# A change to a kernel

A Trainium2 kernel in raw Bass. Each change is traced through the code before it is run; then its result is given, and at the end why.

## The inputs

The reference program's inputs, by name, type and shape:

~~~text
x: float32 [8, 128, 256]
ctx_512: float32 [8, 128, 64]
L0_attn_in_proj_w: float32 [1024, 256]
L0_attn_conv_w: float32 [512, 4]
L0_attn_x_proj_w: float32 [160, 512]
L0_attn_dt_proj_w: float32 [512, 128]
L0_attn_dt_proj_b: float32 [512]
L0_attn_A_log: float32 [512, 16]
L0_attn_D: float32 [512]
L0_attn_out_proj_w: float32 [256, 512]
L0_xattn_Wq: float32 [2048, 256]
L0_xattn_w_kc_q: float32 [16, 128, 192]
L0_xattn_w_kc_kv: float32 [16, 128, 64]
L0_xattn_W_qr: float32 [16, 192, 64]
L0_xattn_W_kr: float32 [16, 64, 64]
L0_xattn_Wo: float32 [256, 2048]
L0_ffn_w_up: float32 [512, 256]
L0_ffn_w_down: float32 [256, 512]
~~~

## The kernel

This version passes the check below. Parts that the changes do not touch are left out, as marked.

~~~python
from contextlib import ExitStack
import numpy as np
import concourse.bass as bass
from concourse import mybir
F32 = mybir.dt.float32
BF16 = mybir.dt.bfloat16
ALU = mybir.AluOpType
ACT = mybir.ActivationFunctionType
AX = mybir.AxisListType
P = 128
T = 8
DM = 256
DI = 512
NST = 16
CONV = 4
RANK = 128
NH = 16
DQ = 192
HQ = DQ // 2
DC = 64
FF = 512
TOK = T * P
KM = DM // P
CI = DI // P
# ... lines 25 to 29 left out
MRING = 2 * (DM + DQ)
BEHIND = 3
PE_SIDE = (4, 8, 12, 15)
ACT_SIDE = (11, 15, NST + 2, NST + 6)
G = 4
HG = NH // G
QC = HG * HQ // P
# ... lines 37 to 43 left out
def need(eng, sem, count):
    if isinstance(count, int) and count <= 0:
        return
# ... lines 47 to 53 stand in the diff
        def sem(name):
# ... lines 55 to 61 stand in the diff
        wupq = sb("wupq", [P, KM, FF], BF16)
        wdnq = sb("wdnq", [P, FF // P, DM], BF16)
        kvT = sb("kvT", [P, T, P])
        kv_rows = sb("kv_rows", [P, T, DC])
        x1T = sb("x1T", [P, KM, TOK])
# ... lines 67 to 79 left out
        mring = sb("mring", [P, 2, MRING])
        dsk_s = sb("dsk_s", [P, CI])
        rkv_s = sb("rkv_s", [P, 2, DC])
        small = sb("small", [P, 64])
# ... lines 84 to 88 left out
        sums = small[:, 28:36].rearrange("p (b h) -> p b h", b=2)
        rsum = small[:, 36:40]
        qmax, qinv, deq = small[:, 40:41], small[:, 41:42], small[:, 43:44]
        qmax2, qinv2, deq2 = small[:, 44:45], small[:, 45:46], small[:, 47:48]
# ... lines 93 to 102 stand in the diff
        wqr_s = mw_flat[0:DC, 0:3072]
        wkr_s = mw_flat[0:DC, 3072:4096]
        kvdup = mw_flat[:, 5120:6144].rearrange("p (t n) -> p t n", t=T)
        U = reg_b[:, 0:4096].rearrange("p (c n) -> p c n", c=CI)
# ... lines 107 to 119 stand in the diff
        bcT = x_t[:, :]
        diag_d = ud_t[:, :].rearrange("p (c n) -> p c n", c=CI)
        wup_raw, wdn_raw = kvT[:, :, :].rearrange("p t n -> p (t n)"), hc[:, 2:4, :].rearrange("p s d -> p (s d)")
# ... lines 123 to 138 left out
        rq = carve(1536).rearrange("p (b a c n) -> p b a c n", b=2, a=2, c=QC)
        qk = carve(512).rearrange("p (b i n) -> p b i n", b=2, i=2)
        prob = carve(1024).rearrange("p (b h n) -> p b h n", b=2, h=HG)
        probT = carve(1024).rearrange("p (b h n) -> p b h n", b=2, h=HG)
        kv_step = carve(64)
        kvT_step = carve(P)
        ctxT = carve(1024).rearrange("p (i n) -> p i n", i=NH // 2)
        x1r = carve(256)
        xpre2 = carve(256)
# ... lines 148 to 150 left out
        hr = carve(512)
        hT = carve(512).rearrange("p (k n) -> p k n", k=FF // P)
        x3 = carve(256)
# ... lines 154 to 160 stand in the diff
        dve_free = sem("dve_free")
        tap3 = sem("tap3"); conv_s = sem("conv_s"); conv_a = sem("conv_a"); silu_s = sem("silu_s")
        abs_s = sem("abs_s"); exp_s = sem("exp_s"); ae_s = sem("ae_s"); a_out = sem("a_out")
# ... lines 164 to 174 stand in the diff
        y2_s = sem("y2_s")
        op_s = sem("op_s"); ln1 = sem("ln1"); rs1 = sem("rs1"); x1_s = sem("x1_s")
        x1Tm = sem("x1Tm"); x1Te = sem("x1Te"); x1_out = sem("x1_out")
        ld_rope = sem("ld_rope"); ld_had = sem("ld_had"); ld_wdn = sem("ld_wdn")
        xa_s = sem("xa_s"); ropem = sem("ropem"); radd = sem("radd"); qmm = sem("qmm")
        qev = sem("qev"); smm = sem("smm"); mx = sem("mx"); pexp = sem("pexp"); ptm = sem("ptm")
        pte = sem("pte"); cxm = sem("cxm"); rcp = sem("rcp")
        nrm = sem("nrm"); kvs_s = sem("kvs_s"); kts_s = sem("kts_s"); cte = sem("cte")
        st_x1 = sem("st_x1"); om = sem("om"); ln2 = sem("ln2"); rs2 = sem("rs2"); x2_s = sem("x2_s")
        t5m = sem("t5m"); t5e = sem("t5e"); t6m = sem("t6m"); q1c = sem("q1c"); q1_s = sem("q1_s")
        t7m = sem("t7m"); t7e = sem("t7e"); t8m = sem("t8m"); relu_s = sem("relu_s"); sq_s = sem("sq_s")
        t9m = sem("t9m"); t9e = sem("t9e"); t10m = sem("t10m"); q2c = sem("q2c"); q2_s = sem("q2_s")
        t11m = sem("t11m"); t11e = sem("t11e"); xr_s = sem("xr_s")
        t12m = sem("t12m"); ln3 = sem("ln3"); rs3 = sem("rs3")
        x3_s = sem("x3_s"); out_s = sem("out_s"); deq_s = sem("deq_s")
        lev_s = sem("lev_s"); lev2_s = sem("lev2_s"); xh_s = sem("xh_s")
        def row(kind, *cs):
            return [(kind, c) for c in cs]
        jobs = row("XA", *range(CI)) + row("XB", *range(CI)) + row("DTR", 0) + row("DT", 0, 1) + row("FF", 0)
        jobs += row("DTR", 1) + row("DT", 2, 3) + row("BC", 0) + row("BCT", 0) + row("UD", 0, 1) + row("Z", 0, 1)
# ... lines 195 to 203 stand in the diff
        for kind, c in jobs:
            if kind == "XA":
                continue
            who = "act" if kind in by_act else "dve"
            tally[who] += 1
            freed[(kind, c)] = (who, tally[who])
        before = {}
# ... lines 211 to 214 left out
        def pair(job):
            return ps[:, 2 * slot_of[job]:2 * slot_of[job] + 2, :]
        def flat(job):
# ... lines 218 to 225 stand in the diff
            sp.dma_start(wx_s, wx).then_inc(ld["wx"], 16)
            sp.dma_start(xT[:, :, 0:512], x_fm[:, :, 0:512]).then_inc(ld["xT"], 16)
            sp.dma_start(a_c, a_log.rearrange("n d -> (n d)").rearrange("(p j) -> p j", p=P)).then_inc(ld["alog"], 16)
            sp.dma_start(xT[:, :, 512:TOK], x_fm[:, :, 512:TOK]).then_inc(ld["xT2"], 16)
            sp.dma_start(convw_s[:, :, :], conv_w).then_inc(ld["convw"], 16)
            sp.dma_start(wz_s, wz).then_inc(ld["wz"], 16)
            sp.dma_start(ident[:, :], ident_c).then_inc(ld["consts"], 16)
            sp.dma_start(dsk_s[:, :], d_skip).then_inc(ld["dsk"], 16)
            sp.dma_start(wxp_s, w_xp).then_inc(ld["xp"], 16)
            sp.dma_start(wdt_s, w_dt).then_inc(ld["xp"], 16)
            sp.dma_start(wup_raw, w_up).then_inc(ld["ffw"], 16)
            sp.dma_start(wdn_raw, w_dn).then_inc(ld["ffw"], 16)
            sp.wait_ge(ae_s, 1)
            sp.dma_start(a_dram.rearrange("n d -> (n d)").rearrange("(p j) -> p j", p=P), a_c).then_inc(a_out, 16)
            sp.dma_start(bdt_bc, b_dt.partition_broadcast(P)).then_inc(ld["bdt"], 16)
            sp.dma_start(ctx_s, ctx_kv).then_inc(ld["ctx"], 16)
            sp.dma_start(rkv_s[:, :, :], rope_kv).then_inc(ld["ctx"], 16)
# ... lines 243 to 247 left out
            sp.dma_start(w_out_s[:, :, :], w_out).then_inc(ld["wout"], 16)
            sp.dma_start(wo_s, w_o).then_inc(ld["wo"], 16)
            sp.dma_start(kckv_s, w_kckv).then_inc(ld["wo"], 16)
            def store_gates(p):
                sp.wait_ge(act_free, freed[("Z", p)][1])
                sp.dma_start(zs_dram[:, :, p * P:(p + 1) * P].rearrange("t d b -> d t b"),
                             zs_st[:, p % 2, :].rearrange("p (t b) -> p t b", t=T)).then_inc(z_out[p % 2], 16)
            def store_skip(p):
                sp.wait_ge(act_free, freed[("UD", p)][1])
# ... lines 257 to 269 stand in the diff
            store_gates(1)
            store_skip(2)
            store_skip(3)
            load_m(0)
# ... lines 274 to 276 left out
            sp.wait_ge(pe_job, pos[("UD", T // 2 - 1)] + 1)
            def stage(t):
                need(sp, udm, t)
                sp.dma_start(ud_t[:, :], ud_dram[t]).then_inc(st_u, 16)
                need(sp, y2_s, t)
                if t == 0:
                    store_gates(2)
                    store_gates(3)
                    for o in z_out:
                        sp.wait_ge(o, 16 * (CI // 2))
                sp.dma_start(zs_t[:, :], zs_dram[t]).then_inc(st_z, 16)
                need(sp, op_s, t)
                sp.dma_start(x_t[:, :].rearrange("p (k n) -> p k n", k=KM), x_tiles[t]).then_inc(st_x, 16)
            def store_x1(t):
# ... lines 291 to 310 stand in the diff
            sp.dma_start(reg_a[:, 0:1536], rope_q).then_inc(ld_rope, 16)
            sp.dma_start(had_s, had).then_inc(ld_had, 16)
            sp.dma_start(wdn_again, w_dn).then_inc(ld_wdn, 16)
            store_x1(T - 1)
            sp.wait_ge(x1_out, 16 * T)
            def stage_x1(t):
# ... lines 317 to 319 left out
                sp.dma_start(x1r, x1_dram[t]).then_inc(st_x1, 16)
# ... lines 321 to 330 left out
        def _(pe):
            def mm(o, l, r, start=True, stop=True):
                return pe.matmul(o, l, r, start=start, stop=stop)
            waited = set()
            def once(s, n):
                if (s.name, n) not in waited:
                    waited.add((s.name, n))
                    pe.wait_ge(s, n)
            for j, job in enumerate(jobs):
                kind, c = job
# ... lines 341 to 345 left out
                if kind in ("XA", "XB"):
                    half = int(kind == "XB")
# ... lines 348 to 369 left out
                elif kind == "DTR":
                    once(ld["xp"], 32)
                    for k in range(CI):
                        pe.wait_ge(silu_s, CI * c + k + 1)
# ... lines 374 to 389 left out
                elif kind == "TU":
                    once(ld["consts"], 16)
                    for i in range(2):
                        t = 2 * c + i
                        for k in range(CI):
                            last = pe.transpose(o[:, i, k * P:(k + 1) * P], U[:, k, t * P:(t + 1) * P], ident[:, :])
# ... lines 396 to 401 stand in the diff
                need(pe, side_e, j - 1)
                if kind == "KV":
                    once(kv_ready, 2)
                    for i in range(T // 2):
                        last = pe.transpose(o[:, i * P:(i + 1) * P], kvdup[:, c * (T // 2) + i, :], ident[:, :])
                elif kind == "P":
                    once(ld["wo"], 32)
                    for i in range(2):
                        for e in range(2):
                            h = 2 * (2 * c + i) + e
                            last = mm(o[e * DC:(e + 1) * DC, i * DM:(i + 1) * DM],
# ... lines 413 to 431 stand in the diff
                return pe.matmul(o, src, ident[:, :], start=start, stop=stop, is_transpose=True,
                                 skip_group_check=True)
            def skip_sum(t):
                need(pe, y2_s, t)
# ... lines 436 to 461 left out
            pe.wait_ge(ld["wout"], 16)
# ... lines 463 to 472 left out
            pe.wait_ge(side_e, len(side))
            def project(t, g):
                k = G * t + g
                if g == 0:
                    pe.wait_ge(x1Te, t + 1)
# ... lines 478 to 502 stand in the diff
                need(pe, pexp, k)
                if g == 0:
                    pe.wait_ge(kts_s, t + 1)
                for i in range(2):
                    for e in range(2):
# ... lines 508 to 524 stand in the diff
                        last = mm(context_of[e * DC:(e + 1) * DC, i * P:(i + 1) * P], kv_step,
                                  probT[:, g % 2, 2 * i + e, :])
                last.then_inc(cxm, 1)
            tail = ps[:, 6, :]
            tail16 = tail.bitcast(BF16)
            def merge_heads(t):
# ... lines 531 to 537 stand in the diff
                    pe.wait_ge(xh_s, t + 1)
                    need(pe, ln3, 4 * t - 3)
                    for k in range(KM):
# ... lines 541 to 579 left out
            def slots(t, proj, merge, ff, lag=True, scan_end=False):
                for g in range(G):
                    k = G * t + g
                    places = [{0: 7, 2: 8}, {0: 9, 2: 10}, {2: 11, 4: 12}, {0: 5, 2: 6}][g]
                    def ffn_at(place):
                        if place in places and (merge if g == 3 else ff):
                            ffn(t - 1 if g == 3 else t - 2, places[place])
# ... lines 587 to 595 left out
                    latents = (lag or g >= 1) and (proj or g < 1)
                    weights = (lag or g >= 2) and (proj or g < 2)
                    if latents:
# ... lines 599 to 613 stand in the diff
            pe.wait_ge(ld_had, 16)
            slots(1, True, True, False)
            with pe.Fori(2, T) as t:
# ... lines 617 to 629 stand in the diff
            merge_heads(T - 1)
            ffn(T - 2, 11)
            ffn(T - 2, 12)
# ... lines 633 to 635 left out
        def _(act):
            def take(job):
                act.wait_ge(pe_job, pos[job] + 1)
            act.wait_ge(ld["alog"], 16)
            act.activation(a_c, a_c, ACT.Exp).then_inc(ae_s, 1)
            act.wait_ge(cst, 1)
            act.activation(spare, neghalf, ACT.Silu).then_inc(act_passed, 1)
            act.wait_ge(ld["convw"], 16)
            def half_of(v, half):
                return v[:, half * 512:(half + 1) * 512]
            def last_tap(c, half):
                take(("XB" if half else "XA", c))
                act.activation(half_of(U[:, c, :], half), half_of(flat(("XA", c)), half), ACT.Copy,
                               scale=convw_s[:, c, CONV - 1:CONV]).then_inc(tap3, 1)
# ... lines 650 to 656 left out
            def gates(p):
# ... lines 658 to 660 left out
                act.activation(zs_st[:, p % 2, :], flat(("Z", p)), ACT.Silu).then_inc(act_free, 1)
            def low_rank(half):
                take(("DTR", half))
                act.activation(half_of(dtr, half), half_of(flat(("DTR", half)), half), ACT.Copy).then_inc(act_free, 1)
# ... lines 665 to 683 left out
            def squares_of(p):
# ... lines 685 to 689 left out
                act.activation(e, e, ACT.Exp, scale=-1.0).then_inc(exp_s, 1)
# ... lines 691 to 697 left out
            def skips(p):
# ... lines 699 to 701 left out
                act.activation(ud_st[:, p % 2, :], flat(("UD", p)), ACT.Copy).then_inc(act_free, 1)
            def decay(t, n):
                act.wait_ge(arg_s, AG * (t - 1) + n // SA + 1)
                need(act, h_s, NST * (t - 1) + n + 1 - RING)
                if t == 1 and n == 0:
                    act.wait_ge(act_free, freed[("Z", CI - 1)][1])
                if t == 1 and n == 2:
                    act.wait_ge(dve_free, freed[("TU", T // 2 - 2)][1])
                act.activation(ps[:, n % RING, :], dA[:, n // SA % RING, n % SA, :], ACT.Exp,
                               scale=-1.0).then_inc(da_s, 1)
            def weigh(t, n):
                act.wait_ge(h_s, NST * (t - 1) + n + 1)
                need(act, y_s, NST * (t - 1) + n + 2 - WRING)
                s = NST + n
                act.activation(hc[:, (n + 1) % WRING, :], H[:, n, :], ACT.Copy,
                               scale=bc[:, t, s:s + 1]).then_inc(hc_s, 1)
# ... lines 718 to 731 left out
            act.activation(hc[:, 0, :], du_r[:, 0, :], ACT.Copy, scale=cb0).then_inc(hc_s, 1)
            def take_x1(t):
# ... lines 734 to 745 stand in the diff
                act.wait_ge(side_m, j + 1)
                if kind == "KV":
                    if c == 0:
                        act.wait_ge(ffq, 1)
                    last = act.activation(kvT[:, c * (T // 2):(c + 1) * (T // 2), :].rearrange("p t n -> p (t n)"), o,
                                          ACT.Copy)
# ... lines 752 to 768 stand in the diff
                    decay(t, n)
                    if n >= BEHIND:
# ... lines 771 to 775 left out
                    if carried and NST + n in ACT_SIDE:
                        take_side(per_step * (t - 2) + ACT_SIDE.index(NST + n))
                take_x1(t - 1)
            for t in range(1, T):
# ... lines 780 to 792 stand in the diff
                for h in range(HG):
                    last = act.activation(prob[:, g % 2, h, :], scores_of[:, h % 2, h // 2, :], ACT.Exp,
                                          bias=negm[:, g % 2, h:h + 1], accum_out=sums[:, g % 2, h:h + 1])
                last.then_inc(pexp, 1)
# ... lines 797 to 803 stand in the diff
                    need(act, om, t)
                act.activation(ctxT[:, 2 * g:2 * g + 2, :].rearrange("p i n -> p (i n)"), context_of,
                               ACT.Copy).then_inc(cte, 1)
            tail = ps[:, 6, :]
            tail16 = tail.bitcast(BF16)
            def ffn(t, step):
                if step == 5:
                    act.wait_ge(t5m, t + 1)
                    act.activation(x2T.rearrange("p k n -> p (k n)"), tail[:, 0:256], ACT.Copy).then_inc(t5e, 1)
                elif step == 9:
                    act.wait_ge(t9m, t + 1)
                    act.activation(hT.rearrange("p k n -> p (k n)"), tail, ACT.Copy).then_inc(t9e, 1)
                elif step == 7:
                    act.wait_ge(t7m, t + 1)
                    act.activation(qT16[:, 0:KM, :].rearrange("p k n -> p (k n)"), tail16[:, 0:256],
                                   ACT.Copy).then_inc(t7e, 1)
                elif step == 8:
                    act.wait_ge(t8m, t + 1)
                    act.wait_ge(deq_s, 2 * t + 1)
                    act.activation(hr, tail, ACT.Relu, scale=deq).then_inc(relu_s, 1)
                    act.wait_ge(relu_s, t + 1)
                    act.activation(hr, hr, ACT.Square).then_inc(sq_s, 1)
                elif step == 11:
                    act.wait_ge(t11m, t + 1)
                    act.activation(qT16.rearrange("p k n -> p (k n)"), tail16[:, 0:512], ACT.Copy).then_inc(t11e, 1)
            def slots(t, proj, merge, ff, lag=True):
                for g in range(G):
                    k = G * t + g
                    if ff and g == 1:
                        ffn(t - 2, 9)
                    if ff and g == 0:
# ... lines 835 to 844 stand in the diff
                        ffn(t - 2, 11)
                    if (lag or g >= 2) and (proj or g < 2):
# ... lines 847 to 865 left out
                ffn(T - 1, step)
        @block.gpsimd
        def _(pool):
            for i, (a, _) in enumerate(LOG1P):
                pool.memset(shift[:, i:i + 1], -a)
            pool.memset(neghalf, -0.5).then_inc(cst, 1)
            pool.memset(ones[:, :], 1.0).then_inc(cst, 1)
            pool.wait_ge(ld["consts"], 16)
            pool.tensor_copy(identb[:, :], ident[:, :]).then_inc(cst, 1)
            pool.wait_ge(ld["dsk"], 16)
            for c in range(CI):
                pool.tensor_scalar(diag_d[:, c, :], ident[:, :], dsk_s[:, c:c + 1], None, ALU.mult).then_inc(diagd_s, 1)
            pool.wait_ge(ld["ctx"], 32)
# ... lines 879 to 884 left out
            pool.tensor_tensor(v[:, :, hd:DC], ctx_s[:, :, 0:hd],
                               rkv_s[:, 1:2, hd:DC].to_broadcast([P, T, hd]), ALU.mult).then_inc(kvp, 1)
            pool.wait_ge(kvp, 3)
            pool.tensor_tensor(kv_rows[:, :, :], kv_rows[:, :, :], v, ALU.add).then_inc(kvp, 1)
            pool.wait_ge(kvp, 4)
            for e in range(2):
                pool.tensor_copy(kvdup[:, :, e * DC:(e + 1) * DC], kv_rows[:, :, :]).then_inc(kv_ready, 1)
            def arg(t, g):
# ... lines 893 to 895 left out
                pool.sem_inc(pool_passed, 1)
# ... lines 897 to 912 left out
            def rope_sum(k, g):
                pool.wait_ge(ropem, k + 1)
                need(pool, qmm, k - 1)
                pool.tensor_tensor(rq[:, g % 2].rearrange("p a c n -> p (a c n)"),
                                   pc[:, g % 2].rearrange("p a c n -> p (a c n)"),
                                   psn[:, g % 2].rearrange("p a c n -> p (a c n)"), ALU.add).then_inc(radd, 1)
            def keep_x2(t):
                pool.wait_ge(x2_s, t + 1)
                need(pool, ln3, 4 * t - 3)
                pool.sem_inc(pool_passed, 1)
                pool.tensor_copy(x2, x2_new).then_inc(xr_s, 1)
            def step_kv(t):
                need(pool, cxm, G * t)
                pool.sem_inc(pool_passed, 1)
                pool.tensor_copy(kv_step, kv_rows[:, bass.ds(t, 1), :].rearrange("p t d -> p (t d)")).then_inc(kvs_s, 1)
            def step_kT(t):
                if isinstance(t, int) and t == 0:
                    pool.wait_ge(side_e, side_pos[("KV", 1)] + 1)
                need(pool, smm, G * t)
                pool.sem_inc(pool_passed, 1)
                pool.tensor_copy(kvT_step, kvT[:, bass.ds(t, 1), :].rearrange("p t n -> p (t n)")).then_inc(kts_s, 1)
# ... lines 934 to 952 left out
            slots(T + 1, False, False, True)
        @block.vector
# ... lines 955 to 960 stand in the diff
                    dve.wait_ge(tap3, CI * half + c + 1)
                    take(("XB" if half else "XA", c))
                    xin = flat(("XA", c))
                    for back in range(1, CONV):
                        lag = back * P
                        lo, hi = (512, TOK) if half else (lag, 512)
# ... lines 967 to 973 left out
                        else:
                            ins.then_inc(dve_free if half else conv_a, 1)
            dve.wait_ge(ld["ffw"], 32)
            dve.tensor_reduce(fsum[:, 0:1], wup_raw, AX.X, ALU.add, apply_absolute_value=True).then_inc(ffs, 1)
            dve.tensor_reduce(fsum[:, 1:2], wdn_raw, AX.X, ALU.add, apply_absolute_value=True).then_inc(ffs, 1)
# ... lines 979 to 985 left out
            def ternary(i, raw, dst):
# ... lines 987 to 989 left out
                dve.tensor_scalar(raw, raw, 1.0, ROUND, ALU.min, ALU.add).then_inc(ffs, 1)
                dve.wait_ge(ffs, n + 2)
                dve.tensor_scalar(dst.rearrange("p k n -> p (k n)"), raw, -ROUND, None, ALU.add).then_inc(ffq, 1)
            def biased(p):
                take(("DT", p))
                dve.tensor_tensor(delta_r[:, 2 * p:2 * p + 2, :], pair(("DT", p)),
                                  bdt_bc.to_broadcast([P, 2, DI]), ALU.add).then_inc(dve_free, 1)
            def step_pair(buf, p):
                return buf[:, 2 * p:2 * p + 2, :].rearrange("p t d -> p (t d)")
            def softplus(p):
                acc = squares[0]
                e = E[:, p % 2, :]
                for i, (_, b) in enumerate(LOG1P):
                    dve.wait_ge(sqr_s, len(LOG1P) * p + i + 1)
                    if i == 0:
                        dve.tensor_scalar(acc, acc, b * b, LOG1P_LEAD, ALU.add, ALU.mult).then_inc(soft_s, 1)
# ... lines 1006 to 1067 left out
            def center(chain, start, xin, st, ag, ve):
# ... lines 1069 to 1073 left out
                dve.tensor_scalar(ve, ag[:, 1:2], LN_EPS, None, ALU.add).then_inc(chain, 1)
# ... lines 1075 to 1114 left out
                                  ALU.mult).then_inc(nrm, 1)
            tail = ps[:, 6, :]
            def norm2(t):
# ... lines 1118 to 1124 stand in the diff
                need(dve, xr_s, t)
                dve.tensor_scalar(x2_new, xpre2, aggr2[:, 0:1], rstd2, ALU.subtract, ALU.mult).then_inc(x2_s, 1)
                dve.wait_ge(x2_s, t + 1)
                need(dve, t5m, t)
                dve.tensor_tensor(xh[:, 0:P], x2_new[:, 0:P], x2_new[:, P:DM], ALU.add)
                dve.tensor_tensor(xh[:, P:DM], x2_new[:, 0:P], x2_new[:, P:DM], ALU.subtract).then_inc(xh_s, 1)
            def quantize(t, n, src, m, inv, de, w, chain, done):
                root = float(np.sqrt(n))
                dve.tensor_reduce(m, src, AX.X, ALU.max, apply_absolute_value=True).then_inc(chain, 1)
# ... lines 1134 to 1139 left out
                dve.tensor_scalar(qf[:, 0:n], src, inv, -QB, ALU.mult, ALU.max).then_inc(chain, 1)
                dve.wait_ge(chain, 5 * t + 4)
                dve.tensor_scalar(qf[:, 0:n], qf[:, 0:n], QB, ROUND, ALU.min, ALU.add).then_inc(chain, 1)
                dve.wait_ge(chain, 5 * t + 5)
                dve.tensor_scalar(qb16[:, 0:n], qf[:, 0:n], -ROUND, None, ALU.add).then_inc(done, 1)
            def ffn(t, step, normed=None):
                if step == 9:
                    dve.wait_ge(sq_s, t + 1)
                    rows = hr.rearrange("p (a b n) -> p a b n", a=2, b=2)
                    mid = qf.rearrange("p (a b n) -> p a b n", a=2, b=2)
                    dve.tensor_tensor(mid[:, 0], rows[:, 0], rows[:, 1], ALU.add)
                    dve.tensor_tensor(mid[:, 1], rows[:, 0], rows[:, 1], ALU.subtract).then_inc(lev_s, 1)
                    dve.wait_ge(lev_s, t + 1)
                    dve.tensor_tensor(rows[:, :, 0], mid[:, :, 0], mid[:, :, 1], ALU.add)
                    dve.tensor_tensor(rows[:, :, 1], mid[:, :, 0], mid[:, :, 1], ALU.subtract).then_inc(lev2_s, 1)
# ... lines 1155 to 1160 left out
                else:
# ... lines 1162 to 1165 left out
                    dve.scalar_tensor_tensor(xpre2, tail[:, 0:DM], deq2, x2, ALU.mult, ALU.add).then_inc(ln3, 1)
# ... lines 1167 to 1225 left out
    return (np.repeat(np.sin(f), 2, axis=-1).astype(np.float32),
            np.repeat(np.cos(f), 2, axis=-1).astype(np.float32))
def _hadamard(n):
# ... lines 1229 to 1231 left out
    return h.astype(np.float32)
def _tiles(a):
    k, n = a.shape
# ... lines 1235 to 1241 stand in the diff
    sk, ck = _rope_tables(P, DC)
    sk = np.concatenate([-sk[:, :DC // 2], sk[:, DC // 2:]], 1)
    return {
        "ident_c": np.eye(P, dtype=np.float32),
# ... lines 1246 to 1252 stand in the diff
    from concourse.bass_utils import run_bass_kernel_spmd
    a = {k: np.asarray(v) for k, v in inputs.items()}
    c = np.ascontiguousarray
# ... lines 1256 to 1261 stand in the diff
        "wx": _tiles(w_in[:DI].T),
        "wz": _tiles(w_in[DI:].T),
        "conv_w": _tiles(a["L0_attn_conv_w"]),
        "w_xp": _tiles(a["L0_attn_x_proj_w"].T),
        "w_dt": c(a["L0_attn_dt_proj_w"].T),
        "b_dt": c(a["L0_attn_dt_proj_b"]),
        "a_log": c(a["L0_attn_A_log"].T),
# ... lines 1269 to 1276 stand in the diff
        "ctx_kv": c(a["ctx_512"].transpose(1, 0, 2)),
        "w_up": c(_tiles(a["L0_ffn_w_up"].T).reshape(P, -1)),
        "w_dn": c(_tiles(a["L0_ffn_w_down"].T).reshape(P, -1)),
# ... lines 1280 to 1286 left out
    args.append(nc.dram_tensor("a_dram", (NST, DI), F32, kind="Internal").ap())
# ... lines 1288 to 1290 left out
~~~

## The check

Each version is built for the chip and then run in the instruction-level simulator with its race detector on. The run must end, and the outputs must be finite and agree with the reference within bounds. A version can fail by a data race, a semaphore race, a deadlock, NaN or inf, wrong values, a read of memory that it has not written, or a refusal by the build. The simulator fills memory that was never written with NaN and refuses most reads of bytes that still belong to an earlier tile.

## Change 1, to the kernel above

~~~diff
--- before.py
+++ after.py
@@ -47,7 +47,7 @@
     eng.wait_ge(sem, count)
 def decoder_layer(nc, x_fm, x_tiles, wx, wz, conv_w, w_xp, w_dt, b_dt, a_log, d_skip, w_out,
                   w_q, w_kcq, w_qr, w_kr, w_kckv, w_o, ctx_kv, w_up, w_dn,
-                  ident_c, rope_q, rope_kv, had, zeros, out, zs_dram, ud_dram, x1_dram, a_dram):
+                  ident_c, rope_q, rope_kv, had, out, zs_dram, ud_dram, x1_dram, a_dram):
     with ExitStack() as stack:
         def sb(name, shape, dt=F32):
             return stack.enter_context(nc.sbuf_tensor(name, shape, dt))
@@ -55,7 +55,8 @@
             return stack.enter_context(nc.semaphore(name))
         ps = stack.enter_context(nc.psum_tensor("ps", [P, 8, 512], F32))
         Mw = sb("Mw", [P, KM, 2, NH * HQ])
-        Nw = sb("Nw", [P, G, 2, 4, P])
+        Nw = sb("Nw", [P, G, 2, 2 * P])
+        xw = sb("xw", [P, 2048])
         Pw = sb("Pw", [P, NH // 2, DM])
         ident = sb("ident", [P, P])
         identb = sb("identb", [P, P], BF16)
@@ -93,10 +94,11 @@
         stats2, aggr2 = small[:, 48:54], small[:, 54:56]
         cb0 = small[:, 62:63]
         spare = small[:, 63:64]
+        keep = small[:, 42:43], small[:, 46:47]
         veps2, rstd2 = small[:, 56:57], small[:, 57:58]
         shift = small[:, 58:62]
         mw_flat = Mw[:, :, :, :].rearrange("p k a n -> p (k a n)")
-        nw_flat = Nw[:, :, :, :, :].rearrange("p g a c n -> p (g a c n)")
+        nw_flat = Nw[:, :, :, :].rearrange("p g a n -> p (g a n)")
         pw_flat = Pw[:, :, :].rearrange("p a m -> p (a m)")
         wo_s = mw_flat[:, 0:4096].rearrange("p (h m) -> p h m", h=NH)
         kckv_s = mw_flat[:, 4096:5120]
@@ -107,13 +109,18 @@
         E = reg_b[:, 4096:6144].rearrange("p (s n) -> p s n", s=2)
         ud_st = reg_b[:, 8192:10240].rearrange("p (s n) -> p s n", s=2)
         squares = [reg_b[:, o:o + 1024] for o in (6144, 7168, 10240, 11264)]
-        xT = nw_flat[:, 0:2048].rearrange("p (k n) -> p k n", k=KM)
-        wx_s = nw_flat[:, 2048:3072].rearrange("p (k n) -> p k n", k=KM)
-        wz_s = nw_flat[:, 3072:4096].rearrange("p (k n) -> p k n", k=KM)
+        xT = xw[:, :].rearrange("p (k n) -> p k n", k=KM)
+        wx_s = nw_flat[:, 0:1024].rearrange("p (k n) -> p k n", k=KM)
+        wz_s = nw_flat[:, 1024:2048].rearrange("p (k n) -> p k n", k=KM)
+        mw_tiles = Mw[:, :, :, :].rearrange("p k a (g c n) -> p (k a) g c n", g=G, c=QC)
+        wqr_both = wqr_s.rearrange("p (a n) -> p a n", a=2)
+        wqr_main = wqr_both[:, :, 0:NH * DC].rearrange("p a (h j) -> p a h j", h=NH)
+        wqr_rest = wqr_both[:, :, NH * DC:NH * HQ].rearrange("p a (h j) -> p a h j", h=NH)
         dtr = pw_flat[:, 0:1024]
         wxp_s = pw_flat[:, 1024:1664].rearrange("p (c n) -> p c n", c=CI)
         zs_st = x1T[:, :, :]
         bdt_bc = mring[:, 0:1, 0:DI]
+        pairs = [mring[:, 0, :], mring[:, 1, :], xw[:, 0:MRING], xw[:, MRING:2 * MRING]]
         ones = x1[:, 0:P]
         a_c = x1[:, P:P + NST * DI // P]
         wdt_s = zs_t[:, :]
@@ -154,7 +161,7 @@
         xh = carve(256)
         qb16 = carve(256).bitcast(BF16)
         qT16 = carve(256).bitcast(BF16).rearrange("p (k n) -> p k n", k=FF // P)
-        names = ("xT xT2 wx wz convw dsk bdt alog xp wqr wo ffw ctx consts wout zero abc0 abc1 abc2 abc3 m0 m1").split()
+        names = ("xT xT2 wx wz convw dsk bdt alog xp wqr wo ffw ctx consts wout abc0 abc1 abc2 abc3 m0 m1 m2 m3").split()
         ld = {n: sem("ld_" + n) for n in names}
         pe_job = sem("pe_job")
         act_free = sem("act_free")
@@ -164,11 +171,11 @@
         soft_s = sem("soft_s"); sqr_s = sem("sqr_s")
         delta_s = sem("delta_s"); diagd_s = sem("diagd_s")
         z_out = [sem(f"z_out{i}") for i in range(2)]; ud_out = [sem(f"ud_out{i}") for i in range(2)]
-        side_m = sem("side_m"); side_e = sem("side_e")
+        keep_s = sem("keep_s"); side_m = sem("side_m"); side_e = sem("side_e")
         kvp = sem("kvp"); kv_ready = sem("kv_ready")
         cst = sem("cst")
         ffs = sem("ffs"); ffq = sem("ffq")
-        dve_passed = sem("dve_passed"); pool_passed = sem("pool_passed"); act_passed = sem("act_passed")
+        dve_passed = sem("dve_passed"); pool_passed = sem("pool_passed"); act_passed = sem("act_passed"); pe_passed = sem("pe_passed")
         arg_s = sem("arg_s"); da_s = sem("da_s"); dah_s = sem("dah_s"); h_s = sem("h_s")
         cb_s = sem("cb_s"); hc_s = sem("hc_s"); y_s = sem("y_s"); udm = sem("udm")
         st_x = sem("st_x"); st_z = sem("st_z"); st_u = sem("st_u")
@@ -195,9 +202,10 @@
         jobs += row("UD", 2, 3) + row("TU", 0, 1) + row("Z", 2, 3) + row("TU", 2, 3)
         slot_of = dict(zip(jobs, (0, 1, 2, 3, 0, 1, 2, 3, 0, 1, 2, 3, 0, 1, 2, 3, 0, 1, 2, 3, 0, 1, 2, 1, 2, 3, 0, 1, 2)))
         by_act = ("Z", "DTR", "UD")
-        side = row("P", *range(4)) + row("KV", 0, 1) + row("N", *range(2 * QC)) + row("M", *range(NH))
+        side = row("P", *range(4)) + row("KV", 0, 1) + row("N", *range(G)) + sum(
+            (row("M", 2 * g, 2 * g + 1) + row("R", g) for g in range(G)), [])
         side_pos = {job: j for j, job in enumerate(side)}
-        per_step = len(side) // (T - 1)
+        per_step = -(-len(side) // (T - 1))
         pos = {job: j for j, job in enumerate(jobs)}
         freed = {}
         tally = {"act": 0, "dve": 0}
@@ -218,8 +226,10 @@
             return pair(job).rearrange("p a n -> p (a n)")
         def side_bank(job):
             return ps[:, 5 + 2 * (side_pos[job] % 2), :]
-        scores_of = ps[:, 3:5, 0:256].rearrange("p e (i n) -> p e i n", i=2)
-        context_of = ps[:, 7, 256:512]
+        scores_of = ps[:, 4:6, 0:256].rearrange("p e (i n) -> p e i n", i=2)
+        latent_of = ps[:, 2:4, 0:P]
+        context_of = ps[:, 3, 256:512]
+        turned, merged = ps[:, 7, :], ps[:, 7, 0:DM]
         block = stack.enter_context(nc.Block())
         @block.sync
         def _(sp):
@@ -257,13 +267,17 @@
                 sp.dma_start(ud_dram[2 * p:2 * p + 2].rearrange("t b d -> b t d"),
                              ud_st[:, p % 2, :].rearrange("p (t d) -> p t d", t=2)).then_inc(ud_out[p % 2], 16)
             def load_m(m):
-                s = m % 2
+                s = m % 4
                 if m == 0:
                     sp.wait_ge(dve_free, freed[("DT", T // 2 - 1)][1])
-                if m >= 2:
-                    sp.wait_ge(side_m, side_pos[("M", 2 * m - 3)] + 1)
-                sp.dma_start(mring[:, s, 0:2 * DM], w_q[:, 2 * m:2 * m + 2, :]).then_inc(ld[f"m{s}"], 16)
-                sp.dma_start(mring[:, s, 2 * DM:MRING], w_kcq[:, 2 * m:2 * m + 2, :]).then_inc(ld[f"m{s}"], 16)
+                if m == 2:
+                    sp.wait_ge(pe_job, pos[("Z", CI - 1)] + 1)
+                if m >= 4:
+                    sp.wait_ge(side_m, side_pos[("R", (m - 4) // 2)] + 1)
+                sp.dma_start(pairs[s][:, 0:2 * DM].rearrange("p (h n) -> p h n", h=2),
+                             w_q[:, 2 * m:2 * m + 2, :]).then_inc(ld[f"m{s}"], 16)
+                sp.dma_start(pairs[s][:, 2 * DM:MRING].rearrange("p (h n) -> p h n", h=2),
+                             w_kcq[:, 2 * m:2 * m + 2, :]).then_inc(ld[f"m{s}"], 16)
             store_skip(0)
             store_skip(1)
             store_gates(0)
@@ -291,20 +305,18 @@
                 sp.wait_ge(x1_s, t + 1)
                 sp.dma_start(x1_dram[t], x1[:, :]).then_inc(x1_out, 16)
             stage(0)
-            sp.wait_ge(pe_job, pos[("Z", CI - 1)] + 1)
-            sp.dma_start(nw_flat, zeros).then_inc(ld["zero"], 16)
             for t in range(1, T):
                 stage(t)
-                for m in range(2, NH // 2):
-                    if side_pos[("M", 2 * m - 3)] // per_step == t - 1 and side_pos[("M", 2 * m - 3)] % per_step < 2:
-                        load_m(m)
+                if t == 2:
+                    load_m(2)
+                    load_m(3)
                 store_x1(t - 1)
                 if t == 1:
                     sp.wait_ge(side_m, side_pos[("P", 3)] + 1)
                     sp.dma_start(wqr_s, w_qr).then_inc(ld["wqr"], 16)
                     sp.dma_start(wkr_s, w_kr).then_inc(ld["wqr"], 16)
-                for m in range(2, NH // 2):
-                    if side_pos[("M", 2 * m - 3)] // per_step == t - 1 and side_pos[("M", 2 * m - 3)] % per_step >= 2:
+                for m in range(4, NH // 2):
+                    if side_pos[("R", (m - 4) // 2)] // per_step == t - 1:
                         load_m(m)
             sp.wait_ge(arg_s, AG * (T - 1))
             sp.wait_ge(da_s, NST * (T - 1))
@@ -396,6 +408,8 @@
                 last.then_inc(pe_job, 1)
             pe.wait_ge(dve_free, freed[("TU", T // 2 - 1)][1])
             def side_job(j):
+                if j >= len(side):
+                    return
                 job = side[j]
                 kind, c = job
                 o = side_bank(job)
@@ -413,19 +427,32 @@
                                       kckv_s[:, h * DC:(h + 1) * DC], wo_s[:, h, :])
                 elif kind == "N":
                     once(ld["wqr"], 32)
-                    for i in range(2):
-                        for ab in range(2):
-                            g = 2 * (c % 2) + i
-                            col = ab * NH * HQ + (QC * g + c // 2) * P
-                            last = mm(o[:, (2 * i + ab) * P:(2 * i + ab + 1) * P], wqr_s[:, col:col + P],
-                                      wkr_s[:, (HG * g + c // 2) * DC:(HG * g + c // 2 + 2) * DC])
+                    for ab in range(2):
+                        v = o[:, ab * 2 * P:(ab + 1) * 2 * P]
+                        for e in range(2):
+                            for i in range(2):
+                                h = HG * c + 2 * i + e
+                                mm(v[i * DC:(i + 1) * DC, e * DC:(e + 1) * DC], wqr_main[:, ab, h, :],
+                                   wkr_s[:, h * DC:(h + 1) * DC])
+                        for i in range(2):
+                            h = HG * c + 2 * i
+                            last = mm(v[i * DC:(i + 1) * DC, P:2 * P],
+                                      wqr_rest[:, ab, h:h + 2, :].rearrange("p h j -> p (h j)"),
+                                      wkr_s[:, h * DC:(h + 2) * DC])
                 elif kind == "M":
-                    m = c // 2
-                    once(ld[f"m{m % 2}"], 32 * (m // 2 + 1))
-                    w = mring[:, m % 2, :]
-                    for k in range(KM):
-                        last = mm(o[:, k * DQ:(k + 1) * DQ], w[:, c % 2 * DM + k * P:c % 2 * DM + (k + 1) * P],
-                                  w[:, 2 * DM + c % 2 * DQ:2 * DM + (c % 2 + 1) * DQ])
+                    once(ld[f"m{c % 4}"], 32 * (c // 4 + 1))
+                    for e in range(2):
+                        for k in range(KM):
+                            last = mm(o[:, (2 * e + k) * P:(2 * e + k + 1) * P],
+                                      pairs[c % 4][:, e * DM + k * P:e * DM + (k + 1) * P],
+                                      pairs[c % 4][:, 2 * DM + e * DQ:2 * DM + e * DQ + P])
+                elif kind == "R":
+                    for h in range(HG):
+                        w, e = pairs[(2 * c + h // 2) % 4], h % 2
+                        for k in range(KM):
+                            last = mm(o[:, (2 * h + k) * DC:(2 * h + k + 1) * DC],
+                                      w[:, e * DM + k * P:e * DM + (k + 1) * P],
+                                      w[:, 2 * DM + e * DQ + P:2 * DM + (e + 1) * DQ])
                 last.then_inc(side_m, 1)
             Y = ps[:, 4, :]
             def turn_onto(o, src, start, stop):
@@ -478,25 +505,23 @@
                 need(pe, ropem, k)
                 for ab in range(2):
                     for c in range(QC):
-                        col = (QC * g + c) * P
                         for kk in range(KM):
-                            last = mm(ps[:, ab, c * P:(c + 1) * P], Mw[:, kk, ab, col:col + P],
-                                      x1T[:, kk, bass.ts(t, P)], kk == 0, kk == KM - 1)
+                            last = mm(ps[:, ab, c * P:(c + 1) * P], mw_tiles[:, 2 * kk + ab, g, c, :], x1T[:, kk, bass.ts(t, P)],
+                                      kk == 0, kk == KM - 1)
                 last.then_inc(xa_s, 1)
             def to_latent(k, g):
                 pe.wait_ge(radd, k + 1)
-                need(pe, qev, k)
-                Q = ps[:, 2, :]
+                need(pe, cte, k - 1)
+                pe.sem_inc(pe_passed, 1)
                 for ab in range(2):
-                    q = rq[:, g % 2, ab]
-                    mm(Q[:, 0:P], Nw[:, g, ab, 0, :], q[:, 0, :], ab == 0, False)
-                    mm(Q[:, P:2 * P], Nw[:, g, ab, 3, :], q[:, 2, :], False, False)
-            def to_latent_halves(g):
-                Q = ps[:, 2, :]
+                    for c, r in ((0, 0), (1, 1), (1, 0), (0, 1)):
+                        rows, cols = slice(r * DC, (r + 1) * DC), slice(c * DC, (c + 1) * DC)
+                        mm(latent_of[cols, r, :], Nw[rows, g, ab, cols], rq[rows, g % 2, ab, c, :], ab == 0, False)
                 for ab in range(2):
-                    q = rq[:, g % 2, ab]
-                    mm(Q[DC:P, 0:P], Nw[:, g, ab, 1, DC:P], q[:, 1, :], False, ab == 1)
-                    last = mm(Q[0:DC, P:2 * P], Nw[:, g, ab, 2, 0:DC], q[:, 1, :], False, ab == 1)
+                    for r in range(2):
+                        rows = slice(r * DC, (r + 1) * DC)
+                        last = mm(latent_of[:, r, :], Nw[rows, g, ab, P:2 * P], rq[rows, g % 2, ab, 2, :],
+                                  False, ab == 1)
                 last.then_inc(qmm, 1)
             def scores(k, t, g):
                 pe.wait_ge(qev, k + 1)
@@ -508,17 +533,18 @@
                         r = slice(e * DC, (e + 1) * DC)
                         last = mm(scores_of[:, e, i, :], qk[r, g % 2, i, :], kvT_step[r, :])
                 last.then_inc(smm, 1)
-            def turn_prob(k, g):
+            def turn_prob(k, t, g):
                 pe.wait_ge(nrm, k + 1)
                 need(pe, pte, k)
+                if g == 0:
+                    need(pe, ln2, 4 * t - 3)
                 for h in range(HG):
-                    last = pe.transpose(ps[:, 5, h * P:(h + 1) * P], prob[:, g % 2, h, :], ident[:, :])
+                    last = pe.transpose(turned[:, h * P:(h + 1) * P], prob[:, g % 2, h, :], ident[:, :])
                 last.then_inc(ptm, 1)
             def context(k, t, g):
                 pe.wait_ge(pte, k + 1)
                 need(pe, cte, k)
                 if g == 0:
-                    need(pe, ln2, 4 * t - 3)
                     pe.wait_ge(kvs_s, t + 1)
                 for i in range(HG // 2):
                     for e in range(2):
@@ -531,7 +557,7 @@
                 pe.wait_ge(cte, G * t + G)
                 need(pe, ln2, 4 * t - 3)
                 for i in range(NH // 2):
-                    last = mm(ps[:, 7, 0:DM], ctxT[:, i, :], Pw[:, i, :], i == 0, i == NH // 2 - 1)
+                    last = mm(merged, ctxT[:, i, :], Pw[:, i, :], i == 0, i == NH // 2 - 1)
                 last.then_inc(om, 1)
             def ffn(t, step):
                 if step == 5:
@@ -599,15 +625,13 @@
                         to_latent(k - 1, (g - 1) % G)
                     ffn_at(1)
                     if weights:
-                        turn_prob(k - 2, (g - 2) % G)
+                        turn_prob(k - 2, t if g >= 2 else t - 1, (g - 2) % G)
                     ffn_at(2)
                     if latents:
-                        to_latent_halves((g - 1) % G)
+                        scores(k - 1, t if g >= 1 else t - 1, (g - 1) % G)
+                    ffn_at(3)
                     if weights:
                         context(k - 2, t if g >= 2 else t - 1, (g - 2) % G)
-                    ffn_at(3)
-                    if latents:
-                        scores(k - 1, t if g >= 1 else t - 1, (g - 1) % G)
                     ffn_at(4)
             pe.wait_ge(cst, 3)
             slots(0, True, False, False, lag=False, scan_end=True)
@@ -617,13 +641,12 @@
                 slots(t, True, True, True)
             last = G * T - 1
             to_latent(last, G - 1)
-            to_latent_halves(G - 1)
             ffn(T - 2, 7)
-            turn_prob(last - 1, G - 2)
+            turn_prob(last - 1, T - 1, G - 2)
             scores(last, T - 1, G - 1)
             ffn(T - 2, 8)
             context(last - 1, T - 1, G - 2)
-            turn_prob(last, G - 1)
+            turn_prob(last, T - 1, G - 1)
             ffn(T - 2, 9)
             context(last, T - 1, G - 1)
             ffn(T - 2, 10)
@@ -734,12 +757,9 @@
                 act.wait_ge(x1Tm, t + 1)
                 act.activation(x1T[:, :, bass.ts(t, P)],
                                ps[:, 6, DM:2 * DM].rearrange("p (k n) -> p k n", k=KM), ACT.Copy).then_inc(x1Te, 1)
-            nv = Nw[:, :, :, :, :].rearrange("p g a c n -> p (g a) c n")
-            lo, hi = slice(0, DC), slice(DC, P)
-            pieces = {0: [((0, 96), 0, lo, lo), ((96, 128), 0, hi, hi)],
-                      1: [((0, 64), 1, hi, lo), ((64, 128), 2, lo, hi)],
-                      2: [((0, 32), 3, lo, lo), ((32, 64), 3, hi, hi), ((64, 128), 3, hi, hi)]}
             def take_side(j):
+                if j >= len(side):
+                    return
                 job = side[j]
                 kind, c = job
                 o = side_bank(job)
@@ -752,17 +772,23 @@
                 elif kind == "P":
                     last = act.activation(pw_flat[:, c * 2 * DM:(c + 1) * 2 * DM], o, ACT.Copy)
                 elif kind == "N":
+                    src = o.rearrange("p (a n) -> p a n", a=2)
                     if c == 0:
-                        act.wait_ge(ld["zero"], 16)
-                    src = o.rearrange("p (x n) -> p x n", n=P)
-                    for (p0, p1), tile, dst, frm in pieces[c // 2]:
-                        last = act.activation(nv[p0:p1, 4 * (c % 2):4 * (c % 2) + 4, tile, dst], src[p0:p1, :, frm],
-                                              ACT.Copy)
+                        act.wait_ge(keep_s, 2 * HG)
+                    act.activation(Nw[:, c, :, 0:P], src[:, :, 0:P], ACT.Copy)
+                    for e in range(2):
+                        cols = slice(P + e * DC, P + (e + 1) * DC)
+                        last = act.activation(Nw[:, c, :, cols], src[:, :, cols], ACT.Copy, scale=keep[e])
                 elif kind == "M":
                     if c == 0:
-                        act.wait_ge(side_m, side_pos[("N", 2 * QC - 1)] + 1)
-                    last = act.activation(Mw[:, :, :, c * HQ:(c + 1) * HQ],
-                                          o[:, 0:2 * DQ].rearrange("p (k a j) -> p k a j", k=KM, a=2), ACT.Copy)
+                        act.wait_ge(side_m, side_pos[("N", G - 1)] + 1)
+                    half = slice(c % 2 * DC, (c % 2 + 1) * DC)
+                    last = act.activation(mw_tiles[:, :, c // 2, 0:2, half].rearrange("p x e j -> p e x j"),
+                                          o.rearrange("p (e x j) -> p e x j", e=2, j=DC), ACT.Copy)
+                elif kind == "R":
+                    last = act.activation(
+                        mw_tiles[:, :, c, 2, :].rearrange("p x (h j) -> p h x j", h=HG),
+                        o.rearrange("p (h x j) -> p h x j", h=HG, x=2 * KM), ACT.Copy)
                 last.then_inc(side_e, 1)
             def scan_step(t, carried):
                 for n in range(NST):
@@ -780,13 +806,14 @@
                 scan_step(t, t > 1)
             for n in range(BEHIND):
                 weigh(T - 1, NST + n - BEHIND)
-            for j in range(len(side) - sum(n >= NST for n in ACT_SIDE), len(side)):
-                take_side(j)
+            for n in ACT_SIDE:
+                if n >= NST:
+                    take_side(per_step * (T - 2) + ACT_SIDE.index(n))
             take_x1(T - 1)
             def take_q(k, g):
                 act.wait_ge(qmm, k + 1)
                 need(act, smm, k - 1)
-                act.activation(qk[:, g % 2].rearrange("p i n -> p (i n)"), ps[:, 2, 0:256], ACT.Copy).then_inc(qev, 1)
+                act.activation(qk[:, g % 2], latent_of, ACT.Copy).then_inc(qev, 1)
             def soft(k, g):
                 act.wait_ge(mx, k + 1)
                 need(act, ptm, k - 1)
@@ -797,7 +824,7 @@
             def take_prob(k, g):
                 act.wait_ge(ptm, k + 1)
                 need(act, cxm, k - 1)
-                act.activation(probT[:, g % 2].rearrange("p h n -> p (h n)"), ps[:, 5, :], ACT.Copy).then_inc(pte, 1)
+                act.activation(probT[:, g % 2].rearrange("p h n -> p (h n)"), turned, ACT.Copy).then_inc(pte, 1)
             def take_ctx(k, t, g):
                 act.wait_ge(cxm, k + 1)
                 if g == 0:
@@ -835,10 +862,10 @@
                         ffn(t - 2, 7)
                     if merge and g == 3:
                         ffn(t - 1, 5)
+                    if (lag or g >= 1) and (proj or g < 1):
+                        take_q(k - 1, (g - 1) % G)
                     if (lag or g >= 2) and (proj or g < 2):
                         take_prob(k - 2, (g - 2) % G)
-                    if (lag or g >= 1) and (proj or g < 1):
-                        take_q(k - 1, (g - 1) % G)
                     if ff and g == 0:
                         ffn(t - 2, 8)
                     if ff and g == 2:
@@ -955,6 +982,9 @@
         def _(dve):
             def take(job):
                 dve.wait_ge(pe_job, pos[job] + 1)
+            for e in range(2):
+                for i in range(HG):
+                    dve.memset(keep[e][i * 32:(i + 1) * 32], float(i % 2 == e)).then_inc(keep_s, 1)
             n_conv = 0
             for half in range(2):
                 for c in range(CI):
@@ -1118,7 +1148,7 @@
                 dve.wait_ge(st_x1, 16 * (t + 1))
                 dve.wait_ge(om, t + 1)
                 need(dve, x3_s, t - 1)
-                dve.tensor_tensor(xpre2, ps[:, 7, 0:DM], x1r, ALU.add).then_inc(ln2, 1)
+                dve.tensor_tensor(xpre2, merged, x1r, ALU.add).then_inc(ln2, 1)
                 dve.wait_ge(ln2, 4 * t + 1)
                 center(ln2, 4 * t + 1, xpre2, stats2, aggr2, veps2)
                 dve.wait_ge(rs2, t + 1)
@@ -1235,7 +1265,8 @@
     return np.ascontiguousarray(a.reshape(k // P, P, n).transpose(1, 0, 2))
 def _constants():
     sin, cos = _rope_tables(P, DQ)
-    ch = (np.arange(QC * P) % HQ).reshape(QC, P)
+    n = np.arange(P)
+    ch = np.stack([n % DC, n % DC, DC + n % (HQ - DC)])
     pick = lambda tab: tab.T[ch].transpose(1, 0, 2)
     rope_q = np.stack([np.stack([pick(cos[:, :HQ]), pick(cos[:, HQ:])], 1),
                        np.stack([pick(sin[:, HQ:]), -pick(sin[:, :HQ])], 1)], 1)
@@ -1246,7 +1277,6 @@
         "rope_q": np.ascontiguousarray(rope_q.reshape(P, -1).astype(np.float32)),
         "rope_kv": np.ascontiguousarray(np.stack([ck, sk], 1).astype(np.float32)),
         "had": _hadamard(P),
-        "zeros": np.zeros((P, G * 2 * 4 * P), np.float32),
     }
 def kernel(**inputs):
     import concourse.bacc as bacc
@@ -1256,6 +1286,8 @@
     x = a["x"]
     w_in = a["L0_attn_in_proj_w"]
     cols = lambda v: c(v.reshape(CI, P).T)
+    kcq = a["L0_xattn_w_kc_q"].transpose(1, 0, 2).reshape(P, NH, 2, HQ)
+    qr = a["L0_xattn_W_qr"].reshape(NH, 2, HQ, DC).transpose(3, 1, 0, 2)
     arrays = {
         "x_fm": _tiles(x.reshape(TOK, DM).T),
         "x_tiles": c(x.transpose(0, 2, 1).reshape(T, KM, P, P).transpose(0, 2, 1, 3)),
@@ -1269,8 +1301,9 @@
         "d_skip": cols(a["L0_attn_D"]),
         "w_out": _tiles(a["L0_attn_out_proj_w"].T),
         "w_q": _tiles(a["L0_xattn_Wq"]),
-        "w_kcq": c(a["L0_xattn_w_kc_q"].transpose(1, 0, 2)),
-        "w_qr": c(a["L0_xattn_W_qr"].reshape(NH, 2, HQ, DC).transpose(3, 1, 0, 2).reshape(DC, -1)),
+        "w_kcq": c(np.concatenate([kcq[..., 0:DC].reshape(P, NH, -1), kcq[..., DC:HQ].reshape(P, NH, -1)], 2)),
+        "w_qr": c(np.concatenate([qr[..., 0:DC].reshape(DC, 2, -1), qr[..., DC:HQ].reshape(DC, 2, -1)], 2)
+                  .reshape(DC, -1)),
         "w_kr": c(a["L0_xattn_W_kr"].transpose(2, 0, 1).reshape(DC, -1)),
         "w_kckv": c(a["L0_xattn_w_kc_kv"].transpose(1, 0, 2).reshape(P, -1)),
         "w_o": _tiles(a["L0_xattn_Wo"].T),
~~~

### Trace

1. Hunks in order.
- `zeros`, its DMA and `ld["zero"]` go.
- `Nw` becomes [P,4,2,256]; new `xw` [P,2048] holds `xT`; `wx_s`, `wz_s` move to `nw_flat[0:2048]`.
- `keep` = `small` columns 42, 46; new views `mw_tiles`, `wqr_main`, `wqr_rest`; `pairs` = two `mring` slots plus `xw[0:896]`, `xw[896:1792]`.
- New semaphores `m2`, `m3`, `keep_s`, `pe_passed`.
- `side`: 4 P, 2 KV, 4 N, then M, M, R per group; `per_step` rounds up.
- PSUM: scores banks 4–5, latents banks 2–3 columns 0:128, context bank 3 columns 256:512, `turned` and `merged` bank 7.
- `load_m`: four slots, new waits and issue points.
- PE: N, M, R rewritten; `to_latent` absorbs its halves; the `ln2` wait moves to `turn_prob`; order becomes latent, turn, scores, context.
- ACT: new evacuations; `take_q` before `take_prob`. DVE: `keep` memsets. Host: layouts.

2. Space and `keep`. `Nw` drops 4096→2048 words and `xw` adds 2048: total unchanged. Columns 42 and 46 lie between `qinv`/`deq` and `qinv2`/`deq2`. Eight memsets start at partitions 0, 32, 64, 96 and raise `keep_s` to 8; `act.wait_ge(keep_s, 2 * HG)` precedes the first read at N0.

3. Side numbering. 22 jobs, `per_step` = ceil(22/7) = 4. The old list held 4+2+6+16 = 28, 28//7 = 4, matching the four entries of `PE_SIDE`. Positions: N 6–9; M0 10, M1 11, R0 12; M2 13, M3 14, R1 15; M4 16, M5 17, R2 18; M6 19, M7 20, R3 21. Indices 22–27 return early on both engines; the ACT tail asks for 4·6+2 = 26 and 27, both empty. `side_e` ends at 22 = `len(side)`.

4. Weight slots. M c waits `m{c%4}` ≥ 32·(c//4+1); two DMAs per load give 32, then 64. Is `xw` free at m=2? `sp.wait_ge(pe_job, pos[("Z", CI - 1)] + 1)` covers Z3, which follows the XA, XB and Z jobs. m=4,5 wait `side_m` ≥ 13 (R0, last reader of slots 0, 1), issued at 12//4 = 3 = t−1, t=4; m=6,7 wait ≥ 16 (R1), 15//4 = 3, also t=4. `stage(4)` before them needs `op_s` ≥ 4 and `udm` ≥ 4; jobs 12–15 need only loads 0–3 and `side_e`. By the ACT index `per_step * (t - 2)` in `scan_step(t)`, jobs 14 and 15 trail step 4, as M jobs in the old schedule did; `stage(5)` now sits behind `side_m` ≥ 16. The PE call sites of `side_job` are left out.

5. Does `Nw` overwrite `wx_s`/`wz_s` early? The removed block carried the Z3 wait via `ld["zero"]`. N0's copy waits `side_m` ≥ 7, raised by PE matmuls issued after all jobs; the Trainium skill (PSUM — Partial Sum Buffer) states matmuls complete in program order. Ordered. `Mw` overwrite of `wqr_s` keeps its wait on `side_m` ≥ 10 (N3).

6. N job values. Four matmuls fill quadrants [i·64, e·64] of columns 0:128 with head 4c+2i+e; two fill columns 128:256 with rows (h,j) 2×32 and columns (h′,d) 2×64. All of the 128×512 is written; all read partitions 0:64, one row tile. `keep[e]` is 1 on 32-row blocks with i%2 = e, retaining h = h′. M copy: chunk e, half c%2 holds head 4g+2(c%2)+e; so chunk c, rows r is head 2r+c, and `Nw[rows r, cols c]` was built with i=r, e=c. `latent_of[cols c, r]` is head 2r+c, matching `qk[r=e, i]` = 2i+e. R: rows h·32, matching rope `DC + n % 32`. Consistent.

7. Accumulation in `to_latent`. At ab=0 four `start=True` matmuls hit (bank 2, partitions 0–63), (bank 3, 64–127), (bank 2, 64–127), (bank 3, 0–63): disjoint bank × quadrant regions. Row tile r always writes bank 2+r, so row tiles share no bank. The start clears bits over `context_of` columns but not data; context matmuls use `start=True`. In the other direction, context clears bank 3 bits only outside the now contiguous latent group.

8. Removed `need(pe, qev, k)`. PE passes `wait_ge(qev, k)` in `scores(k-1)`, one slot before `to_latent(k)`. The write after `take_q(k-1)` stays ordered.

9. Bank 3, PE versus ACT. Slot k: `to_latent(k-1)` waits `cte` ≥ k−2, i.e. `take_ctx(k-3)`, the last context written. `context(k-2)` follows `scores(k-1)`, which waits `qev` ≥ k, so `take_q(k-1)` has finished reading bank 3. `take_ctx(k-2)` waits `cxm`; next `to_latent(k)` waits `cte` ≥ k−1. Tail: `to_latent(31)` waits `cte` ≥ 30 (context 29); `context(30)` follows `scores(31)`; `context(31)` needs `cte` ≥ 31. No overlap. `take_q` and `take_ctx` are both ACT.

10. Banks 4–5. `scores(k)` waits `pexp` ≥ k, so the previous readers are done. First trip, slots(0) with `scan_end`: bank 4 is `Y`, bank 5 a side bank. `pe.wait_ge(side_e, len(side))` frees bank 5. `Y` of step 7: `project(0,0)` needs only `x1Te` ≥ 1, and the `scan_end` interleave is left out. ACT chain: `scores(0)` waits `qev` ≥ 1; `take_q(0)` is issued after `take_x1(T - 1)`, which waits `x1Tm` ≥ 8, downstream of the gating read of `Y`. Bank 4 is free. Is the first `to_latent(0)` clear of the decay ring `ps[:, n % RING]`? Banks 0–1 are written earlier by `project`, and old scores used bank 3, old Q bank 2; `to_latent(0)` waits `radd` ≥ 1 ← `ropem` from DVE. RING and those DVE lines are left out.

11. Bank 7. `turn_prob(k)` overwrites the whole bank, waits `pte` ≥ k. For g=0 it waits `ln2` ≥ 4t−3, the increment of `dve.tensor_tensor(xpre2, merged, ...)` for t−1. With t=1: `ln2` ≥ 1 needs `om` ≥ 1, merge_heads(0), needing `cte` ≥ 4. `context(3)` issues in slot g=1 of t=1; `turn_prob(4)` in g=2. The old `context(4)` held the same wait in slot g=2, after `turn_prob`; the wait moves earlier within that slot, still ahead of `scores(5)`. If merge sat between, PE would hang; merge's position lies in left-out lines 587–595, which precede `latents` in the slot body, so before `turn_prob`. DVE must reach `norm2(0)` without needing `smm` ≥ 6; old order had `scores(5)` after `context(4)` too, so that held. Merge writing bank 7 waits `cte` ≥ 4t+4, which follows `context(4t+3)`, which waited `pte` ≥ 4t+4: `turned` was read.

12. ACT order. `take_q(k-1)` then `take_prob(k-2)` mirror PE's latent, turn. `take_ctx(k-3)` must be reached without `to_latent(k-1)`; it belongs to the previous slot on ACT, lines left out. `ffn_at(3)` is never in `places`; ffn place 2 now falls before `scores`, and ACT's `ffn(t-2, 8)` follows both takes. No cycle among printed lines.

13. Weighing. No printed line shows a certain fault. Possible, in order met: an SP/PE cycle around `side_m` ≥ 16 before `stage(5)`, then a bank 3 conflict at the first `to_latent`. The riskiest new access is PE writing bank 3 beside ACT's context read, closed by `need(pe, cte, k - 1)`; bank 7 is closed by `need(pe, ln2, 4 * t - 3)`. The version is expected to pass.

Verdict before the run: it passes the check (chance of passing: 62 in 100).

### Result

The version passed the check. It also gave the right result on a Trainium2 chip.

## Why change 1 passed

A near version failed with a data race:

~~~text
RaceCondition: Serialization hazard (Pool instruction with Q7 core 2 writing SBUF partitions 32-47 then Pool instruction with Q7 core 0 writing SBUF partitions 32-47): the earlier instruction is Pool instruction #8 and engine Pool is only synchronized with Pool instructions through #4 when the current instruction issues; two Q7 cores both reading, or both writing, the same 16 SBUF partitions at the same time can corrupt data and hang the Pool engine (seen on trn2 hardware). Make the Pool engine wait for the earlier instruction's completion before it issues the current one.
Earlier instruction:
[cut]
~~~

From that version to this one (the hunks that bear on the fault; 6 others are left out):

~~~diff
--- before.py
+++ after.py
@@ -172,9 +172,9 @@
         delta_s = sem("delta_s"); diagd_s = sem("diagd_s")
         z_out = [sem(f"z_out{i}") for i in range(2)]; ud_out = [sem(f"ud_out{i}") for i in range(2)]
-        side_m = sem("side_m"); side_e = sem("side_e")
+        keep_s = sem("keep_s"); side_m = sem("side_m"); side_e = sem("side_e")
         kvp = sem("kvp"); kv_ready = sem("kv_ready")
         cst = sem("cst")
         ffs = sem("ffs"); ffq = sem("ffq")
-        dve_passed = sem("dve_passed"); pool_passed = sem("pool_passed"); act_passed = sem("act_passed")
+        dve_passed = sem("dve_passed"); pool_passed = sem("pool_passed"); act_passed = sem("act_passed"); pe_passed = sem("pe_passed")
         arg_s = sem("arg_s"); da_s = sem("da_s"); dah_s = sem("dah_s"); h_s = sem("h_s")
         cb_s = sem("cb_s"); hc_s = sem("hc_s"); y_s = sem("y_s"); udm = sem("udm")
@@ -772,4 +774,6 @@
                 elif kind == "N":
                     src = o.rearrange("p (a n) -> p a n", a=2)
+                    if c == 0:
+                        act.wait_ge(keep_s, 2 * HG)
                     act.activation(Nw[:, c, :, 0:P], src[:, :, 0:P], ACT.Copy)
                     for e in range(2):
@@ -892,7 +896,4 @@
             for i, (a, _) in enumerate(LOG1P):
                 pool.memset(shift[:, i:i + 1], -a)
-            for i in range(HG):
-                for e in range(2):
-                    pool.memset(keep[e][i * 32:(i + 1) * 32], float(i % 2 == e))
             pool.memset(neghalf, -0.5).then_inc(cst, 1)
             pool.memset(ones[:, :], 1.0).then_inc(cst, 1)
@@ -982,4 +983,7 @@
             def take(job):
                 dve.wait_ge(pe_job, pos[job] + 1)
+            for e in range(2):
+                for i in range(HG):
+                    dve.memset(keep[e][i * 32:(i + 1) * 32], float(i % 2 == e)).then_inc(keep_s, 1)
             n_conv = 0
             for half in range(2):
~~~

The place shown to be fragile is the fill of the new `keep` columns. Each is written in four blocks of 32 partitions, starting at 0, 32, 64 and 96.

The near version issued these as `pool.memset(keep[e][i * 32:(i + 1) * 32], ...)` directly after the `shift` memsets, with no wait. Q7 cores are counted from the operand's start partition. A memset from partition 0 gives 32-47 to core 2, and the `i = 1` memset gives them to core 0. That matches the message. Instruction #8 is likely the last `pool.memset(shift[:, i:i + 1], -a)`, and the later one is likely the first memset starting at 32.

The deciding rule comes from the message: two cores writing the same 16 partitions at once can corrupt data and hang Pool on trn2. The Trainium skill (GPSIMD Engine Reference) adds that consecutive Pool instructions do not hold the cores against each other.

The `shift`, `neghalf` and `ones` memsets remain unsynchronized in the passing code. All start at partition 0, so each core keeps its own partitions.

This version moves the fill to `dve.memset(...).then_inc(keep_s, 1)`: eight writes to disjoint bytes, with no Q7 cores involved. `act.wait_ge(keep_s, 2 * HG)`, a count of 8, orders them before the first `scale=keep[e]` read.

The trace in hindsight. Two steps present old order as new. Step 4 says `stage(5)` now sits behind `side_m` ≥ 16, but the old code already had that wait there: `("M", 3)` stood at position 15, so `load_m(3)` was issued at t=4 and waited for 16. Step 12 says ffn place 2 now falls before `scores`, but `ffn_at(2)` preceded `scores` in the old order too. Steps 7 to 9 and 11 carried the pass by closing banks 2, 3 and 7. Step 2 counted the eight memsets and the wait for 8, but never noted that VectorE rather than Pool is what makes the 32-partition starts safe; step 13 ranked other risks above it.

Left-out lines underlay step 4 (`side_job` call sites), step 10 (`RING`, the `scan_end` interleave), step 11 (the position of `merge_heads`, a guess) and step 12 (the place of `take_ctx`). The run ended with no race reported, which settles for the check the doubts over `side_m` ≥ 16 before `stage(5)` and over bank 3 at the first `to_latent`.

To carry over. When a change adds writes to partition sub-ranges that start above 0, check the engine: on Pool, count the Q7 cores from each operand's start partition and look for a completion wait wherever two unsynchronized instructions give the same 16 partitions to different cores.
